# A change to a kernel

A Trainium2 kernel in Tile for eight cores. Each change is traced through the code before it is run; then its result is given, and at the end why.

## The inputs

From the reference program:

~~~python
kernel_name = 'mk_decoder_preln_d1_seqx_r8_a776a7'
~~~

The reference program's inputs, by name, type and shape, before any split over the cores:

~~~text
x: bfloat16 [32, 128, 128]
ctx_1024: bfloat16 [32, 128, 128]
L0_attn_gamma: bfloat16 [128]
L0_attn_beta: bfloat16 [128]
L0_attn_W_qkv: bfloat16 [384, 128]
L0_attn_W_out: bfloat16 [128, 128]
L0_ffn_w_gate: bfloat16 [512, 128]
L0_ffn_w_up: bfloat16 [512, 128]
L0_ffn_w_down: bfloat16 [128, 512]
~~~

## The kernel

This version passes the check below. Parts that the changes do not touch are left out, as marked.

~~~python
import math
import numpy as np
import ml_dtypes
import concourse.bass as bass
import concourse.tile as tile
from concourse import mybir
F32 = mybir.dt.float32
BF = mybir.dt.bfloat16
F16 = mybir.dt.float16
A = mybir.AluOpType
AF = mybir.ActivationFunctionType
AX = mybir.AxisListType
ET = mybir.EngineType
B = 4
S = 128
D = 128
H = 16
HD = 8
EPS = 1e-5
WINDOW = 32
SCALE = 1.0 / float(np.sqrt(HD))
NEG = -1e30
DEN_MAX = 1e30
MAGIC = 1536.0
LNB = float(np.log(127.0 / EPS / 128))
BURN = 0
FILL = 0.95
# ... lines 28 to 73 stand in the diff
    return {"x": sh, "ctx_1024": sh}
def _consts():
    ident = np.eye(128, dtype=np.float32)
    p = np.arange(128)
    hm = ((p[:, None] // 8) % 4 == np.arange(4)[None, :]).astype(np.float32)
    idr = (p[:, None] % 32 == np.arange(32)[None, :]).astype(np.float32)
    k, q = p[None, :] % 64 - 32, p[:, None] % 32
    mask = np.where((k <= q) & (k >= q - WINDOW), 0.0, NEG)
    return np.concatenate([ident, hm, idr, mask], axis=1).astype(ml_dtypes.bfloat16)
# ... lines 83 to 91 stand in the diff
    def pe(self, o):
        k = o["w"][0][2:]
        d, c, a, z, n = next(v for p, v in sorted(self.KINDS.items(), key=lambda x: -len(x[0])) if k.startswith(p))
        f = 0.5 if o["b"] in SPL and k[:2] in ("pg", "pu", "ph", "pd") else 1.0
        return d * f, c * f, a, z, n * f if k[:2] in ("ph", "pd") else n
    def __init__(self, pairs=2):
        self.ops = []
        self.writer = {}
        self.units = {"S": pairs, "P": 7 - 2 * pairs}
        self.avail = {}
        self.touch = {}
    def op(self, eng, dur, fn, r=(), w=(), b=None, bonus=0.0, tch=()):
        deps = set()
        for k in tuple(r) + tuple(w):
            deps.update(self.writer.get(k, ()))
        i = len(self.ops)
        opens = [k for k in w if k[1] == ":" and k not in self.touch]
        for k in tuple(r) + tuple(w) + tuple(tch):
            if k[1] == ":":
                self.touch.setdefault(k, []).append(i)
        for k in w:
            self.writer.setdefault(k, []).append(i)
        t0 = max([self.avail.get(k, 0.0) for k in r], default=0.0)
        alts = eng if isinstance(eng, tuple) else ((eng, dur),)
        self.ops.append(dict(alts=alts, d=min(x[1] for x in alts), fn=fn, deps=deps, b=b, bonus=bonus, t0=t0, opens=opens, i=i, w=tuple(w), flex=isinstance(eng, tuple)))
        return i
# ... lines 118 to 124 left out
    def schedule(self, noise=None, pick=None):
# ... lines 126 to 141 left out
        free = {"G": 2300.0}
# ... lines 143 to 152 left out
        order, start, end, eng = [], [0.0] * n, [0.0] * n, [None] * n
        while ready:
# ... lines 155 to 175 left out
            if e == "PE":
                dw, c, a, z, ns = self.pe(o)
                unit = 66.0 if t >= self.WARM else 107.0
# ... lines 179 to 215 left out
def build(s, V, SC, G, PE, T, PS, send, slow=False):
    op = s.op
    ident = lambda: T("cst")[:, 0:128]
    def cpy(e, out, in_):
        SC.copy(out, in_) if e == "A" else (V if e == "V" else G).tensor_copy(out, in_)
# ... lines 221 to 225 left out
    def prep():
        op("PE", 60, lambda: PE.matmul(PS("P:pgb", [128, 2], F32)[:], T("gb")[:], T("cst")[0:2, 0:2]), ["gb", "cst"], ["P:pgb"], bonus=9000)
        op("V", 75, lambda: V.tensor_copy(T("gbf")[:], PS("P:pgb")[:]), ["P:pgb"], ["gbf"], bonus=9000)
        def f():
            pw = PS("P:pw", [128, 3, 128], BF)
            for t in range(3):
                PE.transpose(pw[:, t, :], T("wqkv")[:, t, :], ident())
        op("PE", 321, f, ["wqkv", "cst"], ["P:pw"], bonus=9000)
        def f(e):
            cpy(e, T("wT").rearrange("d (p t) -> d t p", t=3), PS("P:pw")[:])
        op((("V", 465), ("A", 372)), 0, f, ["P:pw"], ["wT"], bonus=9000)
        op("G", 550, lambda: G.tensor_copy(T("hm")[:], T("cst")[:, 128:132].unsqueeze(2).broadcast_to([128, 4, S])), ["cst"], ["hm"], bonus=9000)
        def f():
            PE.transpose(PS("P:pwo", [128, 128], BF)[:], T("wout")[:], ident())
        op("PE", 107, f, ["wout", "cst"], ["P:pwo"], bonus=2000)
        op((("A", 158), ("V", 131)), 0, lambda e: cpy(e, T("woT")[:], PS("P:pwo")[:]), ["P:pwo"], ["woT"], bonus=2000)
        def f():
            pc = PS("P:pc", [128, B, S], BF)
            for b in range(B):
                PE.transpose(pc[:, b, :], T("ctx")[:, b, :], ident())
        op("PE", 428, f, ["ctx", "cst"], ["P:pc"], bonus=3000)
        op((("A", 478), ("V", 331)), 0, lambda e: cpy(e, T("cT")[:], PS("P:pc")[:]), ["P:pc"], ["cT"], bonus=3000)
        for b in range(B):
            op("G", 250, lambda b=b: G.tensor_copy(T("Vc")[:, b, :, 0:HD], T("ctx")[:, b].rearrange("p (h e) -> p h e", h=H)),
               ["ctx", "Vc0"], [f"Vc{b}"], b=b, bonus=3000)
            op("G", 1110, lambda b=b: G.tensor_tensor(
                T("Km")[:, b], T("cT")[:, b, :].unsqueeze(1).broadcast_to([128, 4, S]),
                T("cst")[:, 128:132].unsqueeze(2).broadcast_to([128, 4, S]), A.mult),
               ["cT", "cst"], [f"Km{b}"], b=b, bonus=3000)
        op("G", 230, lambda: G.tensor_copy(T("idh")[:], ident()), ["cst"], ["idh"], bonus=1000)
# ... lines 256 to 258 left out
        op("PE", 120, lambda: PE.matmul(PS("P:pwm", [128, 4], F32)[:, 0:3], T("onesf")[:], T("wsum")[:]),
           ["wsum0", "wsum1", "wsum2", "onesf"], ["P:pwm"])
        op("V", 75, lambda: V.tensor_scalar(T("wm")[:], PS("P:pwm")[:, 0:3], 1.0 / 65536.0, EPS, A.mult, A.max), ["P:pwm"], ["wm"])
        op("V", 75, lambda: V.reciprocal(T("ws")[:], T("wm")[:]), ["wm"], ["ws"])
        op("G", 230, lambda: G.tensor_scalar(T("cK")[:], T("wm")[:, 0:1], T("wm")[:, 0:1], T("wm")[:, 1:2], A.mult, A.mult), ["wm"], ["cK"])
        op("G", 230, lambda: G.tensor_scalar(T("cK2")[:], T("cK")[:], 1.0 / (127.0 * 127.0), None, A.mult), ["cK"], ["cK2"])
        op("G", 230, lambda: G.tensor_scalar(T("md")[:], T("wm")[:, 2:3], EPS / 127.0, None, A.mult), ["wm"], ["md"])
        for i in range(3):
            op((("V", 323), ("G", 659)), 0, lambda e, i=i: (V if e == "V" else G).tensor_scalar(T(f"wt1_{i}")[:], T(f"wf{i}")[:], T("ws")[:, i:i + 1], MAGIC, A.mult, A.add), [f"wf{i}", "ws"], [f"wt1{i}"])
            op("V", 202, lambda i=i: V.tensor_scalar(T(f"wt2_{i}")[:], T(f"wt1_{i}")[:], MAGIC + 1.0, MAGIC - 1.0, A.min, A.max), [f"wt1{i}"], [f"wt2{i}"])
            def f(i=i):
                pt = PS(f"P:pt{i}", [128, 4, 128], F16)
                for c in range(4):
                    src = T(f"wt2_{i}")[:, c * 128:(c + 1) * 128] if i < 2 else T(f"wt2_{i}").rearrange("d (p c) -> d c p", c=4)[:, c, :]
                    PE.transpose(pt[:, c, :], src, T("idh")[:])
            op("PE", 500, f, [f"wt2{i}", "idh"], [f"P:pt{i}"])
# ... lines 275 to 278 left out
    def rstd(mvn, n, b, scale, bias, post, dur2=94):
        op("A", 188, lambda: SC.activation(T(f"ln{n}{b}", [128, 1], F32)[:], T(f"mv{mvn}{b}")[:, 1:2], AF.Ln, scale=scale, bias=bias()),
           [f"mv{mvn}{b}"], [f"ln{n}{b}"], b)
        op("A", dur2, lambda: SC.activation(T(f"r{n}{b}", [128, 1], F32)[:], T(f"ln{n}{b}")[:], AF.Exp, scale=-0.5, bias=post()),
# ... lines 283 to 285 left out
    def batch(b):
        def o(eng, dur, fn, r, w, tch=()):
            op(eng, dur, fn, r, w, b, tch=tch)
# ... lines 289 to 294 left out
        if slow:
            attn_true_max(1, b, lambda g, j: T("sQm")[32 * g:32 * g + 32, j, :], lambda g, j: T("sk")[32 * g:32 * g + 32, :], BF)
        else:
            o((("V", 223), ("G", 763)), 0, lambda e: (V if e == "V" else G).tensor_scalar(t("xh", [128, D], BF)[:], xb(), mv()[:, 0:1], T("R_two")[:, b:b + 1], A.subtract, A.mult), [f"mva{b}", f"R_two{bs}"], [f"xh{b}"])
            o("PE", 107, lambda: PE.transpose(p("pxt", [128, S], BF)[:], t("xh")[:], ident()), [f"xh{b}", "cst"], [f"P:pxt{b}"])
            o((("V", 252), ("A", 344)), 0, lambda e: V.tensor_scalar(T("xT")[:, b, 32:], p("pxt")[:], T("gbf")[:, 0:1], T("gbf")[:, 1:2], A.mult, A.add) if e == "V"
              else SC.activation(T("xT")[:, b, 32:], p("pxt")[:], AF.Identity, scale=T("gbf")[:, 0:1], bias=T("gbf")[:, 1:2]), [f"P:pxt{b}", "gbf"], [f"xT{b}"])
            def f():
                pq = p("pq", [128, 4, S], F32)
                for n in range(2):
                    PE.matmul(pq[:, n, :], T("wT")[:, n * 128:(n + 1) * 128], T("xT")[:, b, 32:])
                for n in range(2):
                    for h in range(2):
                        PE.matmul(pq[64 * h:64 * h + 64, 2 + n, :], T("xT")[:, b, 64 * n + 32 * h:64 * n + 32 * h + 64], T("wT")[:, 256:384])
            o("PE", 537, f, [f"xT{b}", "wT", "pads"], [f"P:pq{b}"])
# ... lines 310 to 316 stand in the diff
                    r = 32 * g
                    PE.matmul(sp[g // 2][:, g % 2, 0].rearrange("p s j q -> p (s j) q"), T("cst")[r:r + 32, 164:292],
                              T("cst")[r:r + 32, 132:164].unsqueeze(1).broadcast_to([32, 8, 32]), start=True, stop=False)
                for i in range(4):
                    for g in range(4):
                        r = 32 * g
                        h = 64 * (i % 2)
                        PE.matmul(sp[g // 2][h:h + 64, g % 2, 0, i // 2], T("qk")[r:r + 32, b, 1, 32 * i:32 * i + 64],
                                  T("Qm")[r:r + 32, b, :, 32 * i:32 * i + 32], start=False, stop=i >= 2)
            o("PE", 646, f, [f"Qm{b}", "cst"], [f"S:s10{b}", f"S:s11{b}"])
            for gp in range(2):
                o("A", 478, lambda gp=gp: SC.activation(t("P1", [128, 4, 2, 4, 32], BF)[:, 2 * gp:2 * gp + 2].rearrange("p g s j q -> p g (s j q)"),
                                                        PS(f"S:s1{gp}{b}")[:, :, 0].rearrange("p g s j q -> p g (s j q)"), AF.Exp, scale=SCALE),
# ... lines 330 to 343 stand in the diff
        rstd("b", "b", b, 1.0, cb(0), zero)
        o((("V", 256), ("G", 763)), 0, lambda e: (V if e == "V" else G).tensor_scalar(t("xh2", [128, D], BF)[:], t("x1")[:], t("mvb")[:, 0:1], t("rb")[:], A.subtract, A.mult), [f"rb{b}"], [f"xh2{b}"])
        o("PE", 200, lambda: PE.transpose(p("pxt2", [128, S], BF)[:], t("xh2")[:], ident()), [f"xh2{b}"], [f"P:pxt2{b}"])
        o((("V", 131), ("A", 158)), 0, lambda e: cpy(e, t("qT", [128, S], BF)[:], p("pxt2")[:]), [f"P:pxt2{b}"], [f"qT{b}"])
        if slow:
            attn_true_max(2, b, lambda g, j: t("qT")[32 * g:32 * g + 32, :], lambda g, j: T("sKm")[32 * g:32 * g + 32, j, :], F32)
        else:
            def f():
                sp = [PS(f"S:s2{gp}{b}", [128, 2, 4, 128], F32) for gp in range(2)]
                for j in range(4):
                    for g in range(4):
                        r = 32 * g
                        PE.matmul(sp[g // 2][:, g % 2, j, :], T("Km")[r:r + 32, b, j, :], t("qT")[r:r + 32, :])
            o("PE", 535, f, [f"qT{b}", f"Km{b}"], [f"S:s20{b}", f"S:s21{b}"])
            for gp in range(2):
                o("A", 904, lambda gp=gp: SC.activation(t("P2", [128, 4, 4, 128], BF)[:, 2 * gp:2 * gp + 2].rearrange("p g j q -> p (g j q)"),
                                                        PS(f"S:s2{gp}{b}").rearrange("p g j q -> p (g j q)"), AF.Exp, scale=SCALE),
# ... lines 361 to 367 stand in the diff
        o("A", 188, lambda: SC.activation(t("lnc", [128, 1], F32)[:], t("sq2")[:], AF.Ln, scale=1.0 / D ** 3, bias=cb(0)()), [f"sq2{b}"], [f"lnc{b}"])
        o("A", 188, lambda: SC.activation(t("rc", [128, 1], F32)[:], t("lnc")[:], AF.Exp, scale=-0.5, bias=cb(2)()), [f"lnc{b}"], [f"rc{b}"])
        o("V", 203, lambda: V.tensor_reduce(t("am", [128, 1], F32)[:], t("xc")[:], AX.X, A.max, apply_absolute_value=True), [f"xc{b}", "xci"], [f"am{b}"])
        o("V", 75, lambda: V.reciprocal(t("ra", [128, 1], F32)[:], t("am")[:]), [f"am{b}"], [f"ra{b}"])
        o("V", 130, lambda: V.tensor_scalar(t("sq", [128, 1], F32)[:], t("ra")[:], 127.0, t("rc")[:], A.mult, A.min), [f"ra{b}", f"rc{b}"], [f"sq{b}"])
        o((("V", 196), ("G", 339)), 0, lambda e: (V if e == "V" else G).tensor_scalar(t("zq", [128, D], F16)[:], t("xc")[:, 0:D], t("sq")[:], MAGIC, A.mult, A.add), [f"sq{b}"], [f"zq{b}"])
        o("PE", 200, lambda: PE.transpose(p("pzt", [128, S], F16)[:], t("zq")[:], T("idh")[:]), [f"zq{b}", "idh"], [f"P:pzt{b}"])
        o((("V", 131), ("A", 251)), 0, lambda e: addi(e, t("zT", [128, S], BF)[:], p("pzt")[:], -MAGIC, cb(3)()), [f"P:pzt{b}"], [f"zT{b}"])
        o("G", 257, lambda: G.tensor_scalar(t("av", [128, 1], F32)[:], t("am")[:], t("rc")[:], 127.0, A.mult, A.max), [f"am{b}", f"rc{b}"], [f"av{b}"])
        o("G", 257, lambda: G.tensor_scalar(t("c2", [128, 1], F32)[:], t("av")[:], t("av")[:], (EPS / 127.0 ** 2) ** 2, A.mult, A.mult), [f"av{b}"], [f"c2{b}"])
        o("G", 315, lambda: G.tensor_scalar(t("cv", [128, 1], F32)[:], t("c2")[:], t("av")[:], T("cK2")[:], A.mult, A.mult), [f"c2{b}", "cK2"], [f"cv{b}"])
        ue = b in UE
        us = lambda: t("us", [128, 512], F16) if ue else p("pu", [128, 512], F32)
        for i, (lo, hi) in enumerate(((0, 256), (256, 512)) if b in SPL else ((0, 512),)):
            c = lambda m, i=i: f"{m}{i}{b}" if b in SPL else f"{m}{b}"
            k = (hi - lo) / 512.0
            z = slice(lo, hi)
            o("PE", 73 + 427 * k, lambda z=z: PE.matmul(p("pg", [128, 512], F32)[:, z], t("zT")[:], T("wq0")[:, z]), [f"zT{b}", "wq0"], [f"P:pg{b}", c("gk")])
            o("PE", 427 * k, lambda z=z: PE.matmul(p("pu", [128, 512], F32)[:, z], t("zT")[:], T("wq1")[:, z]), [f"zT{b}", "wq1"], [f"P:pu{b}", c("uk")])
# ... lines 387 to 389 left out
            o("V", 68 + (267 if ue else 534) * k, lambda z=z: V.tensor_tensor(t("tt", [128, 512], BF)[:, z], us()[:, z], t("rg")[:, z], A.mult), [c("us") if ue else c("uk"), c("rg")], [c("tt")], [] if ue else [f"P:pu{b}"])
            o("V" if b in SPL else (("V", 335), ("G", 1110)), 68 + 267 * k, lambda e="V", z=z: (V if e == "V" else G).tensor_tensor(t("hh")[:, z], t("tt")[:, z], t("rg")[:, z], A.mult), [c("tt")], [f"hh{b}"])
        o("V", 603, lambda: V.tensor_reduce(t("ha", [128, 1], F32)[:], t("hh")[:], AX.X, A.max, apply_absolute_value=True), [f"hh{b}", "hhi"], [f"ha{b}"])
        o("V", 75, lambda: V.reciprocal(t("ih0", [128, 1], F32)[:], t("ha")[:]), [f"ha{b}"], [f"ih0{b}"])
        o("V", 130, lambda: V.tensor_scalar(t("ih", [128, 1], F32)[:], t("ih0")[:], t("cv")[:], 127.0, A.min, A.mult), [f"ih0{b}", f"cv{b}"], [f"ih{b}"])
        o("G", 233, lambda: G.tensor_scalar(t("sd0", [128, 1], F32)[:], t("ha")[:], t("cv")[:], 1.0, A.mult, A.max), [f"ha{b}", f"cv{b}"], [f"sd0{b}"])
        o("G", 233, lambda: G.tensor_scalar(t("sd", [128, 1], F32)[:], t("sd0")[:], T("md")[:], None, A.mult), [f"sd0{b}", "md"], [f"sd{b}"])
        def tr(cs):
            pht = p("pht", [128, 512], F16)
            for c in cs:
                PE.transpose(pht[:, c * 128:(c + 1) * 128], t("hq")[:, c * 128:(c + 1) * 128], T("idh")[:])
        def dn(cs):
            pd = p("pd", [128, D], F32)
            for c in cs:
                PE.matmul(pd[:], t("hT")[:, c * 128:(c + 1) * 128], T("wq2")[:, c * 128:(c + 1) * 128], start=c == 0, stop=c == 3)
        for i, (lo, hi) in enumerate(((0, 256), (256, 512)) if b in SPL else ((0, 512),)):
            c = lambda m, i=i: f"{m}{i}{b}" if b in SPL else f"{m}{b}"
            k = (hi - lo) / 512.0
            z = slice(lo, hi)
            cs = range(lo // 128, hi // 128)
            o("V", 129 + 134 * k, lambda z=z: V.tensor_scalar(t("hq", [128, 512], F16)[:, z], t("hh")[:, z], t("ih")[:], MAGIC, A.mult, A.add), [f"ih{b}"], [c("hq")])
            o("PE", 73 + 427 * k, lambda cs=cs: tr(cs), [c("hq")], [f"P:pht{b}", c("hk")])
            o((("V", 65 + 266 * k), ("A", 143 + 428 * k)), 0, lambda e, z=z: addi(e, t("hT", [128, 512], BF)[:, z], p("pht")[:, z], -MAGIC, cb(3)()), [c("hk")], [c("hT")], [f"P:pht{b}"])
            o("PE", 22 + 428 * k, lambda cs=cs: dn(cs), [c("hT"), "wq2"], [f"P:pd{b}"])
        o("V", 263, lambda: V.scalar_tensor_tensor(T("smine")[:] if slow else T("mine")[:, b], p("pd")[:], t("sd")[:], t("x2")[:], A.mult, A.add), [f"P:pd{b}", f"sd{b}"], [f"mine{b}"])
        o("G", 200, lambda: send(b), [f"mine{b}"], [f"sent{b}"])
    def pv(n, b, P, v, vk, odt):
        t = lambda m, *a: T(f"{m}{b}", *a)
        p = lambda m, *a: PS(f"P:{m}{b}", *a)
        def f(half):
# ... lines 420 to 427 stand in the diff
    s.avail.update(x0=2120, cst=2780, wqkv=3480, x1=4300, gb=3500, ctx=5050, wout=5300, wf0=5600, wf1=6000, wf2=6400)
    def ln1():
        for b in range(B):
            op("V", 202, lambda b=b: V.bn_stats(T(f"sta{b}", [128, 6], F32)[:], T("x")[:, b, :]), ["x0" if b == 0 else "x1"], [f"sta{b}"], b)
            op("V", 75, lambda b=b: V.bn_aggr(T("mva")[:, b, :], T(f"sta{b}")[:]), [f"sta{b}"], [f"mva{b}"], b)
        allmv = [f"mva{b}" for b in range(B)]
        for n, sl, mk, b in (("0", slice(0, 1), ["mva0"], 0), ("1", slice(1, B), allmv[1:], 1)):
            op("A", 188, lambda sl=sl: SC.activation(T("lna2")[:, sl], T("mva")[:, sl, 1], AF.Ln, scale=1.0 + EPS, bias=cb(1)()), mk, ["lna2_" + n], b)
            op("A", 94, lambda sl=sl: SC.activation(T("R_two")[:, sl], T("lna2")[:, sl], AF.Exp, scale=-0.5), ["lna2_" + n], ["R_two" + n], b)
        op("A", 188, lambda: SC.activation(T("lna1")[:], T("mva")[:, :, 1], AF.Ln, bias=cb(0)()), allmv, ["lna1"], 0, -4000)
        op("A", 94, lambda: SC.activation(T("R_one")[:], T("lna1")[:], AF.Exp, scale=-0.5), ["lna1"], ["R_one"], 0, -4000)
        op("G", 233, lambda: G.tensor_tensor(T("nm0")[:], T("mva")[:, :, 0], T("R_one")[:], A.mult), ["R_one"], ["nm0"], 0)
        op("G", 233, lambda: G.tensor_scalar(T("nm")[:], T("nm0")[:], -1.0, None, A.mult), ["nm0"], ["nm"], 0)
        op("G", 233, lambda: G.tensor_scalar(T("p1")[:], T("R_one")[:], 1.0, None, A.add), ["R_one"], ["p1"], 0)
    def attn_true_max(n, b, q, k, odt):
        def f():
            if n == 1:
                pv_ = PS(f"P:tv{b}", [128, 128], F32)
                PE.matmul(pv_[:], T("sxT")[:], T("wT")[:, 256:384])
                V.tensor_copy(T("tm_v", [128, D], BF)[:], pv_[:])
            vals = (lambda h: T("tm_v")[:, HD * h:HD * h + HD]) if n == 1 else (lambda h: T("sctx")[:, HD * h:HD * h + HD])
            sc = T("tm_s", [128, 4, 128], F32)
            mx = T("tm_m", [128, 4, 1], F32)
            pr = T("tm_p", [128, 4, 128], BF)
            pT = T("tm_t", [128, 4, 128], BF)
            den = T("tm_d", [128, H, 1], F32)
            rec = T("tm_r", [128, H, 1], F32)
            ov = T("tm_o", [128, H, HD], F32)
            for g in range(4):
                ps = PS(f"P:ts{n}{g}{b}", [128, 4, 128], F32)
                for j in range(4):
                    PE.matmul(ps[:, j, :], q(g, j), k(g, j))
                if n == 1:
                    V.tensor_tensor(sc[:], ps[:], T("tm_k")[:].unsqueeze(1).broadcast_to([128, 4, 128]), A.add)
                else:
                    V.tensor_copy(sc[:], ps[:])
                V.tensor_reduce(mx[:], sc[:], AX.X, A.max)
                V.tensor_tensor(sc[:], sc[:], mx[:].broadcast_to([128, 4, 128]), A.subtract)
                SC.activation(pr[:], sc[:], AF.Exp, scale=SCALE)
                V.tensor_reduce(den[:, 4 * g:4 * g + 4, :], pr[:], AX.X, A.add)
                pt = PS(f"P:tt{n}{g}{b}", [128, 4, 128], BF)
                for j in range(4):
                    PE.transpose(pt[:, j, :], pr[:, j, :], ident())
                V.tensor_copy(pT[:], pt[:])
                po = PS(f"P:to{n}{g}{b}", [128, 4, HD], F32)
                for j in range(4):
# ... lines 474 to 480 stand in the diff
        rv = lambda: T("recs").rearrange("p a h -> p (a h)")
        op("V", 210, lambda: V.tensor_scalar(T("in1")[:], rv(), 1.0 / DEN_MAX, None, A.is_ge), rk, ["in1"], bonus=-3000)
        op("V", 290, lambda: V.scalar_tensor_tensor(T("in2")[:], rv(), DEN_MAX, T("in1")[:], A.is_le, A.mult, accum_out=T("okp")[:]), ["in1"], ["okp"], bonus=-3000)
        op("PE", 100, lambda: PE.matmul(PS("P:pok", [1, 1], F32)[:], T("okp")[:], T("onesf")[:, 0:1]), ["okp"], ["P:pok"], bonus=-3000)
        op((("V", 75), ("A", 100)), 0, lambda e: cpy(e, T("ok")[:], PS("P:pok")[:]), ["P:pok"], ["ok"], bonus=-3000)
        op("G", 200, lambda: send(B), ["ok"], ["sentok"], bonus=-3000)
    if not slow:
        prep()
        ln1()
    for b in range(1 if slow else B):
        batch(b)
    if not slow:
        guard()
def kernel(tc: tile.TileContext, ins: dict, outs: list) -> None:
    nc = tc.nc
    V, SC, G, PE = nc.vector, nc.scalar, nc.gpsimd, nc.tensor
# ... lines 497 to 503 left out
    ):
        tiles, psum = {}, {}
        def T(name, shape=None, dt=None):
            if name not in tiles:
                tiles[name] = sb.tile(shape, dt, name=name)
            return tiles[name]
# ... lines 510 to 518 left out
        every = T("every", [64, B, 8, 2 * D], BF)
        mine = T("mine", [128, B, D], BF)
        x = T("x", [128, B, D], BF)
        ctx = T("ctx", [128, B, D], BF)
# ... lines 523 to 525 left out
        wf = [T(f"wf{i}", [128, 512], BF) for i in range(3)]
        gb = T("gb", [2, 128], BF)
        for n, sh, dt in (("gbf", [128, 2], F32), ("wT", [128, 384], BF), ("woT", [128, 128], BF),
                          ("cT", [128, B, S], BF), ("Km", [128, B, 4, S], BF), ("idh", [128, 128], F16), ("junk", [128, 512], BF),
                          ("spin", [128, 512], BF), ("wsum", [128, 3], F32), ("wm", [128, 3], F32), ("ws", [128, 3], F32), ("cK", [128, 1], F32),
                          ("cK2", [128, 1], F32), ("md", [128, 1], F32), ("cbias", [128, 4], F32), ("recs", [128, 2 * B, H], F32), ("in1", [128, 2 * B * H], F32), ("in2", [128, 2 * B * H], F32),
# ... lines 532 to 538 stand in the diff
            T(f"wt2_{i}", [128, 512], F16)
            T(f"wq{i}", [128, 512], BF)
        for b in range(B):
            T(f"xc{b}", [128, D + 1], F32)
            T(f"hh{b}", [128, 513], BF)
        xin = ins["x"][:, :, :].rearrange("b p d -> p b d")
# ... lines 545 to 557 left out
        V.memset(T("spin")[:], 0.0)
        V.memset(cbias[:, 0:1], EPS)
        V.memset(cbias[:, 1:2], EPS * EPS)
        V.memset(cbias[:, 2:3], LNB)
        V.memset(cbias[:, 3:4], -MAGIC)
# ... lines 563 to 570 stand in the diff
            G.memset(T(f"hh{b}")[:, 512:513], 1e-30)
        flags = T("oks")
        with tc.manual_schedule(engines={ET.PE, ET.DVE, ET.Activation, ET.Pool, ET.SP}):
            with tc.collective(replica_groups=[list(range(8))], shared_outs=[every[:], flags[:]], sems=B + 1) as cc:
                incs = {}
                def send(b):
                    if b == B:
                        incs[b] = cc.remote_dma_broadcast_einops(flags[:], T("ok")[:], remote_sem=cc.sems[b], repeat="R p f -> S p (R f)")
                    else:
                        incs[b] = cc.remote_dma_broadcast_einops(every[:, b], mine[:, b], remote_sem=cc.sems[b], repeat="R (p t) f -> S p R (t f)", sizes=dict(t=2))
                build(s, V, SC, G, PE, T, PS, send)
                nm = s.names()
                order, start, end = s.schedule([PRIO.get(k, 0) for k in nm], [PICK.get(k) for k in nm])
# ... lines 584 to 595 left out
                ov = out[:, :, :].rearrange("(r b) (p t) d -> b p r (t d)", b=B, t=2)
                for b in sorted(range(B), key=lambda b: end[s.writer[f"mine{b}"][0]]):
                    cc.wait_inc(cc.sems[b], incs[b], acquire=[every[:, b]])
                    nc.sync.dma_start(out=ov[b], in_=every[:, b])
                cc.wait_inc(cc.sems[B], incs[B], acquire=[flags[:]])
# ... lines 601 to 603 left out
        with tc.If(nbad > 0):
            T("tm_k", [128, 128], BF)
            nc.sync.dma_start(out=T("tm_k")[:], in_=kdram[:])
            again = T("again", [64, B, 8, 2 * D], BF)
            s2 = Sched()
            s2.bank_of = {}
            psum.clear()
            build(s2, V, SC, G, PE, T, PS2, lambda b: None, slow=True)
            srcs = (("xT", T("xT")[:, :, 32:], [128, S], BF), ("k", T("qk")[:, :, 1, 32:], [128, S], BF), ("Qm", T("Qm")[:], [128, 4, S], BF),
                    ("Km", T("Km")[:], [128, 4, S], BF), ("ctx", ctx[:], [128, D], BF), ("res", T("res")[:], [128, D], F32))
            for n, _, sh, dt in srcs:
                T("s" + n, sh, dt)
            T("smine", [128, D], BF)
            with tc.For_i(0, B, 1) as i:
                for n, src, sh, dt in srcs:
                    V.tensor_copy(T("s" + n)[:].unsqueeze(1), src[:, bass.ds(i, 1)])
                for o in s2.ops:
                    o["fn"](o["alts"][0][0]) if o["flex"] else o["fn"]()
                V.tensor_copy(mine[:, bass.ds(i, 1)], T("smine")[:].unsqueeze(1))
            with tc.collective(replica_groups=[list(range(8))], shared_outs=[again[:]], sems=B) as cc:
                incs = [cc.remote_dma_broadcast_einops(again[:, b], mine[:, b], remote_sem=cc.sems[b], repeat="R (p t) f -> S p R (t f)", sizes=dict(t=2)) for b in range(B)]
                for b in range(B):
                    cc.wait_inc(cc.sems[b], incs[b], acquire=[again[:, b]])
                    nc.sync.dma_start(out=ov[b], in_=again[:, b])
~~~

## The check

Each version is built for the chip and then run in the instruction-level simulator with its race detector on. The run must end, and the outputs must be finite and agree with the reference within bounds. A version can fail by a data race, a semaphore race, a deadlock, NaN or inf, wrong values, a read of memory that it has not written, or a refusal by the build. The simulator fills memory that was never written with NaN and refuses most reads of bytes that still belong to an earlier tile. Tile gives a tile its slot at its first write; tiles of one tag take their slots in the order in which the code first writes them, while other ready work may be reordered; a deadlock over slots is found when the kernel is built.

## Change 1, to the kernel above

~~~diff
--- before.py
+++ after.py
@@ -28,46 +28,51 @@
 UE = (0, 1, 2)
 SPL = (3,)
 PRIO = {
-    "P:pgb": 14164, "gbf": -16874, "P:pw": 3473, "wT": 33691, "hm": 5409, "P:pwo": 19787, "woT": 18428, "P:pc": 27104, "cT": 48900, "Vc0": 7756,
-    "Km0": 7645, "Vc1": 15300, "Km1": 4008, "Vc2": 28370, "Km2": 19244, "Vc3": 32532, "Km3": 4220, "idh": 23569, "wsum0": -6005, "wsum1": 6452,
-    "wsum2": 11741, "P:pwm": -34949, "wm": -6147, "ws": 11141, "cK": -16772, "cK2": 11402, "md": -12323, "wt10": -3961, "wt20": 9569, "P:pt0": 7976,
-    "wq0": -11487, "wt11": -14660, "wt21": 3476, "P:pt1": -2531, "wq1": -5096, "wt12": -14721, "wt22": -32972, "P:pt2": -36176, "wq2": -6295,
-    "sta0": 38099, "mva0": 1841, "sta1": 16305, "mva1": 5158, "sta2": 17792, "mva2": 21904, "sta3": 25386, "mva3": -2354, "lna2_0": 5763,
-    "R_two0": 18738, "lna2_1": 5735, "R_two1": 1930, "lna1": 9810, "R_one": 23538, "nm0": 18253, "nm": 47494, "p1": 20753, "xh0": 8359,
-    "P:pxt0": 22005, "xT0": 16225, "P:pq0": 17108, "qk0": 13345, "Qm0": -6249, "Vx0": 6933, "S:s100": 10578, "P100": 24029, "P110": 50741,
-    "res0": 20571, "P:po10": 15459, "P:po10#1": 6185, "rec10": 9859, "on10": 14855, "P:pot0": 26817, "oT0": 6598, "P:px10": 39026, "x10": 16963,
-    "stb0": 903, "mvb0": 18961, "lnb0": -7732, "rb0": 34934, "xh20": 18313, "P:pxt20": 28894, "qT0": 28391, "S:s200": 16704, "P200": 46331,
-    "P210": 4081, "P:po20": 20337, "P:po20#1": 39822, "rec20": 6162, "on20": 2405, "x20": 20993, "stc0": 17704, "mvc0": 19761, "lnc0": 12482,
-    "rc0": 8865, "xc0": 35399, "am0": 19690, "ra0": 21361, "sq0": 7843, "zq0": 16279, "P:pzt0": 7478, "zT0": 23252, "av0": 14660, "c20": 15818,
-    "cv0": 6869, "P:pg0": 25709, "P:pu0": 4595, "rg0": 34129, "tt0": 17724, "hh0": 19494, "ha0": 29967, "ih00": 31239, "ih0": -1320, "hq0": 41437,
-    "sd00": 15439, "sd0": 26168, "P:pht0": -4072, "hT0": 22434, "P:pd0": 51736, "mine0": -7683, "sent0": 33714, "xh1": 11957, "P:pxt1": 34647,
-    "xT1": -2663, "P:pq1": 38747, "qk1": -4454, "Qm1": -4965, "Vx1": 26186, "S:s101": 14451, "P101": 41124, "P111": 22375, "res1": -15180,
-    "P:po11": 11541, "P:po11#1": -3071, "rec11": 21030, "on11": -22439, "P:pot1": 11885, "oT1": 9542, "P:px11": 28255, "x11": 15127, "stb1": 1757,
-    "mvb1": 29331, "lnb1": 18281, "rb1": 6933, "xh21": 11222, "P:pxt21": 17989, "qT1": 16138, "S:s201": -1792, "P201": 31762, "P211": 1610,
-    "P:po21": 22669, "P:po21#1": 15132, "rec21": 14212, "on21": -3091, "x21": 10567, "stc1": -457, "mvc1": 5745, "lnc1": -23537, "rc1": 2246,
-    "xc1": 8104, "am1": 10448, "ra1": -5068, "sq1": 24585, "zq1": -14854, "P:pzt1": 622, "zT1": 4076, "av1": -5848, "c21": -253, "cv1": -18847,
-    "P:pg1": 8405, "P:pu1": -5367, "rg1": 19265, "tt1": 96, "hh1": -6734, "ha1": 14865, "ih01": -17331, "ih1": -388, "hq1": 4788, "sd01": 5646,
-    "sd1": 21741, "P:pht1": 7678, "hT1": -20511, "P:pd1": 24480, "mine1": 2876, "sent1": 29036, "xh2": 2279, "P:pxt2": 23236, "xT2": 49932,
-    "P:pq2": 15703, "qk2": 30820, "Qm2": 8001, "Vx2": 8174, "S:s102": 2058, "P102": 35642, "P112": 15536, "res2": 26842, "P:po12": -3997,
-    "P:po12#1": -6491, "rec12": 15341, "on12": 15134, "P:pot2": 7027, "oT2": 18619, "P:px12": 2893, "x12": 12546, "stb2": -5100, "mvb2": 2873,
-    "lnb2": -3458, "rb2": 18486, "xh22": 9453, "P:pxt22": 12374, "qT2": -22918, "S:s202": 7220, "P202": 8903, "P212": -7653, "P:po22": 17194,
-    "P:po22#1": 13832, "rec22": 18476, "on22": 98, "x22": 1270, "stc2": 948, "mvc2": 10324, "lnc2": -24616, "rc2": -4544, "xc2": 16143, "am2": 8211,
-    "ra2": -10564, "sq2": 28038, "zq2": -4720, "P:pzt2": -4795, "zT2": 11866, "av2": 6530, "c22": 1204, "cv2": 15941, "P:pg2": 6118, "P:pu2": -8460,
-    "rg2": 18046, "tt2": 3010, "hh2": 6145, "ha2": -1542, "ih02": -1312, "ih2": 3532, "hq2": 15311, "sd02": 33802, "sd2": 30746, "P:pht2": -15957,
-    "hT2": 18929, "P:pd2": 29830, "mine2": -15578, "sent2": 6336, "xh3": 4737, "P:pxt3": 20460, "xT3": -5649, "P:pq3": -4068, "qk3": 2451,
-    "Qm3": 1784, "Vx3": 5024, "S:s103": 8263, "P103": -8125, "P113": 21457, "res3": -8247, "P:po13": -26485, "P:po13#1": -18962, "rec13": 4115,
-    "on13": -5447, "P:pot3": -1141, "oT3": 7093, "P:px13": -17909, "x13": -15581, "stb3": -1612, "mvb3": -239, "lnb3": 3911, "rb3": 15845,
-    "xh23": -10544, "P:pxt23": -3002, "qT3": 15627, "S:s203": 17708, "P203": 40525, "P213": 19073, "P:po23": 4635, "P:po23#1": 15323, "rec23": 11513,
-    "on23": -17214, "x23": 15210, "stc3": 6937, "mvc3": -1521, "lnc3": -4486, "rc3": 525, "xc3": 3884, "am3": 23482, "ra3": 11178, "sq3": 18118,
-    "zq3": 20002, "P:pzt3": 3067, "zT3": 23163, "av3": 26199, "c23": 5683, "cv3": 14658, "P:pg3": 24481, "P:pu3": 17925, "rg3": 44165, "tt3": 15441,
-    "hh3": 12184, "ha3": 7666, "ih03": 36457, "ih3": 16437, "hq3": 24459, "sd03": 12938, "sd3": 30864, "P:pht3": 29119, "hT3": 17099, "P:pd3": 28059,
-    "mine3": 9679, "sent3": 51296,
+    "P:pgb": 969927, "gbf": 963582, "P:pw": 385269, "wT": 978793, "hm": 109982, "P:pwo": 1102070, "woT": 30322, "P:pc": 771668, "cT": 481069,
+    "Vc0": 682684, "Km0": 895579, "Vc1": -138159, "Km1": 699336, "Vc2": 883667, "Km2": 720676, "Vc3": 510776, "Km3": 450212, "idh": 263314,
+    "wsum0": -112610, "wsum1": 1034035, "wsum2": 388852, "P:pwm": 1636563, "wm": 211689, "ws": 505783, "cK": 496520, "cK2": 790194, "md": 675610,
+    "wt10": 121156, "wt20": 549939, "P:pt0": 248462, "wq0": 322457, "wt11": 34563, "wt21": 1639990, "P:pt1": 219372, "wq1": 515372, "wt12": 780130,
+    "wt22": 497484, "P:pt2": -306117, "wq2": -73234, "sta0": 452530, "mva0": 1182133, "sta1": 253791, "mva1": 727289, "sta2": 703603, "mva2": -365127,
+    "sta3": 371597, "mva3": -162949, "lna2_0": 989836, "R_two0": 133434, "lna2_1": 416696, "R_two1": 830555, "lna1": 681503, "R_one": 519790,
+    "nm0": 573657, "nm": 850036, "p1": 1431251, "xh0": 693702, "P:pxt0": 650550, "xT0": 240653, "P:pq0": 1084048, "qk0": 732882, "Qm0": 492900,
+    "Vx00": 700092, "Vx10": 713155, "S:s100": 471288, "P100": 410598, "P110": -23498, "res0": 1156993, "P:po10": 603799, "P:po10#1": 592113,
+    "rec10": 772112, "on10": 1399149, "P:pot0": 341289, "oT0": -585166, "P:px10": 1032557, "x10": 57217, "stb0": 550099, "mvb0": 600222,
+    "lnb0": 771275, "rb0": 196199, "xh20": 647168, "P:pxt20": 1127674, "qT0": 1048076, "S:s200": 1408493, "P200": 662657, "P210": -29769,
+    "P:po20": 61287, "P:po20#1": 686144, "rec20": 1464365, "on20": 658115, "x20": 529942, "xc0": 922722, "sq20": 1400787, "lnc0": 388747,
+    "rc0": 136367, "am0": 876412, "ra0": 1123775, "sq0": 1373336, "zq0": 334289, "P:pzt0": 40146, "zT0": 710802, "av0": 915879, "c20": -153808,
+    "cv0": 216155, "P:pg0": 616238, "P:pu0": -745485, "rg0": 451355, "us0": 1437080, "tt0": 623032, "hh0": 1138711, "ha0": 477251, "ih00": 40884,
+    "ih0": 539715, "sd00": 267199, "sd0": 188603, "hq0": 102395, "P:pht0": 575810, "hT0": 1149380, "P:pd0": 143161, "mine0": 693296, "sent0": 681743,
+    "xh1": 1104975, "P:pxt1": 733078, "xT1": 979211, "P:pq1": 830226, "qk1": 1205921, "Qm1": 1106098, "Vx01": -694077, "Vx11": 1104764,
+    "S:s101": 835364, "P101": 919249, "P111": 806940, "res1": 615273, "P:po11": 742676, "P:po11#1": 1150746, "rec11": -449396, "on11": -85413,
+    "P:pot1": 309579, "oT1": 686147, "P:px11": 678298, "x11": -143249, "stb1": 177267, "mvb1": 613071, "lnb1": 1247873, "rb1": 642023, "xh21": 509949,
+    "P:pxt21": 356445, "qT1": 371745, "S:s201": 272909, "P201": 411297, "P211": 834015, "P:po21": 516863, "P:po21#1": 892245, "rec21": 72423,
+    "on21": 356532, "x21": 492088, "xc1": 791921, "sq21": 154118, "lnc1": 584617, "rc1": 222361, "am1": 44502, "ra1": 661323, "sq1": 336528,
+    "zq1": 785135, "P:pzt1": 790792, "zT1": 526167, "av1": 382003, "c21": 484973, "cv1": 1282798, "P:pg1": 520004, "P:pu1": -192183, "rg1": -308140,
+    "us1": 832864, "tt1": 855374, "hh1": 643895, "ha1": 685022, "ih01": 674905, "ih1": 755831, "sd01": 1328183, "sd1": 506358, "hq1": 249961,
+    "P:pht1": 949103, "hT1": -33192, "P:pd1": 505443, "mine1": 685982, "sent1": 629861, "xh2": 912387, "P:pxt2": 1157729, "xT2": 723750,
+    "P:pq2": 526573, "qk2": 419352, "Qm2": -34456, "Vx02": 529523, "Vx12": 935062, "S:s102": 320338, "P102": 1110052, "P112": 530373, "res2": 700986,
+    "P:po12": 895926, "P:po12#1": 844764, "rec12": 536528, "on12": 844258, "P:pot2": 326614, "oT2": -312759, "P:px12": 976226, "x12": -51064,
+    "stb2": 411928, "mvb2": 155110, "lnb2": 883814, "rb2": 89133, "xh22": 181209, "P:pxt22": 743073, "qT2": 1007420, "S:s202": 321212, "P202": 388030,
+    "P212": 1059898, "P:po22": 633818, "P:po22#1": 239842, "rec22": -27036, "on22": 332236, "x22": 207674, "xc2": 1094128, "sq22": 308054,
+    "lnc2": 686204, "rc2": 523497, "am2": -47563, "ra2": 997895, "sq2": 468361, "zq2": 183627, "P:pzt2": 782075, "zT2": 756858, "av2": 158280,
+    "c22": 402474, "cv2": -382748, "P:pg2": 854187, "P:pu2": 1198829, "rg2": 473017, "us2": 93018, "tt2": 859420, "hh2": 304914, "ha2": 397439,
+    "ih02": 944485, "ih2": 1510174, "sd02": 618677, "sd2": -67129, "hq2": -26836, "P:pht2": 420648, "hT2": 579083, "P:pd2": 841121, "mine2": 719873,
+    "sent2": 1714592, "xh3": 981198, "P:pxt3": 448506, "xT3": 1043986, "P:pq3": 352708, "qk3": 1073944, "Qm3": 267633, "Vx03": -6527, "Vx13": -134046,
+    "S:s103": 1159933, "P103": 474267, "P113": 577453, "res3": 292431, "P:po13": 1211904, "P:po13#1": 292641, "rec13": 761964, "on13": 694746,
+    "P:pot3": 206214, "oT3": 582308, "P:px13": 315789, "x13": 1128646, "stb3": 8010, "mvb3": 342138, "lnb3": 155315, "rb3": 1117043, "xh23": 365279,
+    "P:pxt23": 653878, "qT3": -318018, "S:s203": 233553, "P203": -101326, "P213": -109935, "P:po23": 330504, "P:po23#1": 487454, "rec23": 358138,
+    "on23": 722212, "x23": 1002963, "xc3": 782949, "sq23": -85886, "lnc3": 754682, "rc3": 859594, "am3": 1626731, "ra3": 737126, "sq3": 372748,
+    "zq3": 706503, "P:pzt3": 1182950, "zT3": 609958, "av3": 780368, "c23": 476906, "cv3": 468662, "P:pg3": 406237, "P:pu3": 1001412, "rg03": 771228,
+    "tt03": 238019, "hh3": -752123, "P:pg3#1": 206022, "P:pu3#1": 1326314, "rg13": 837728, "tt13": 825962, "hh3#1": 1003148, "ha3": 470220,
+    "ih03": 495267, "ih3": 723866, "sd03": 313658, "sd3": 587131, "hq03": 815961, "P:pht3": 1473900, "hT03": 463097, "P:pd3": -508934, "hq13": 173396,
+    "P:pht3#1": -42296, "hT13": -99727, "P:pd3#1": 680901, "mine3": 754968, "sent3": 1318942, "in1": 405016, "okp": 489227, "P:pok": -85947,
+    "ok": -657732, "sentok": 540511,
 }
 PICK = {
-    "woT": "V", "cT": "V", "wq0": "V", "wq1": "V", "wq2": "V", "xT0": "V", "Vx0": "A", "oT0": "V", "xh20": "V", "qT0": "V", "x20": "V", "xc0": "G",
-    "hh0": "V", "oT1": "V", "xh21": "G", "x21": "G", "xc1": "G", "zq1": "G", "zT1": "A", "hh1": "V", "hT1": "A", "xh2": "V", "xT2": "V", "Vx2": "A",
-    "oT2": "V", "xh22": "G", "x22": "G", "xc2": "G", "zq2": "G", "zT2": "A", "hh2": "V", "hT2": "V", "xh3": "V", "xT3": "A", "Vx3": "A", "oT3": "V",
-    "xh23": "V", "xc3": "G", "hh3": "V",
+    "wT": "A", "woT": "V", "wq0": "V", "wt11": "G", "wt12": "G", "wq2": "V", "xh0": "V", "Vx00": "V", "Vx10": "A", "oT0": "V", "qT0": "V", "xc0": "V",
+    "zq0": "V", "zT0": "V", "hh0": "G", "hT0": "A", "xh1": "V", "xT1": "V", "Vx01": "A", "oT1": "V", "qT1": "V", "zq1": "G", "hT1": "A", "xh2": "G",
+    "xT2": "V", "Vx02": "V", "hT2": "A", "xh3": "V", "Vx03": "A", "Vx13": "A", "oT3": "A", "xh23": "V", "zq3": "G", "zT3": "A", "hT03": "V",
+    "ok": "A",
 }
 def input_shard_spec():
     sh = (("core_a", "core_b", "hbm"), None, None)
@@ -83,9 +88,9 @@
 GOOD = float(128 * 2 * B * H)
 class Sched:
     LAT = {"PE": 200.0}
-    WARM, TICK, DUTY, SWITCH = 5000.0, 3413.0, 3300.0, 109.0
+    WARM, TICK, DUTY, SWITCH = 5000.0, 3413.0, 3450.0, 109.0
     KINDS = {"pw": (197, 384, 0, 0, 6), "pgb": (27, 0, 0, 0, 2), "pxt": (66, 128, 0, 0, 2), "pq": (330, 512, 0, 3, 12), "s1": (373, 768, 1, 2, 40),
-             "po1": (205, 40, 4, 4, 64), "pot": (66, 128, 0, 0, 2), "px1": (66, 128, 0, 0, 2), "s2": (264, 512, 1, 1, 32), "po2": (130, 72, 0, 0, 16),
+             "po1": (170, 144, 4, 4, 32), "pot": (150, 128, 5, 5, 8), "px1": (66, 128, 0, 0, 2), "s2": (264, 512, 1, 1, 32), "po2": (130, 72, 0, 0, 16),
              "pzt": (66, 128, 0, 0, 2), "pg": (263, 512, 0, 0, 2), "pu": (263, 512, 0, 0, 2), "pht": (264, 512, 0, 0, 8), "pd": (264, 512, 0, 0, 8),
              "pt": (264, 512, 0, 0, 8), "pc": (264, 512, 0, 0, 8), "pwo": (66, 128, 0, 0, 2), "pwm": (110, 0, 0, 0, 2), "pok": (66, 0, 0, 0, 2)}
     FETCH = 3650.0
@@ -310,7 +315,10 @@
             o("A", 265, lambda: SC.copy(T("qk")[:, b, :, 32:], p("pq")[:, 0:2, :]), [f"P:pq{b}"], [f"qk{b}"])
             o("V", 335, lambda: V.tensor_tensor(T("Qm")[:, b], T("qk")[:, b, 0, 32:].unsqueeze(1).broadcast_to([128, 4, S]), T("hm")[:], A.mult),
               [f"qk{b}", "hm"], [f"Qm{b}"])
-            o((("A", 265), ("V", 331)), 0, lambda e: cpy(e, T("Vx")[:, b, :, :, 0:HD], p("pq")[:, 2:4, :].rearrange("p s (h e) -> p s h e", h=H)), [f"P:pq{b}", "Vx0"], [f"Vx{b}"])
+            for r in range(2):
+                z = slice(64 * r, 64 * r + 64)
+                o((("A", 265), ("V", 331)), 0, lambda e, r=r, z=z: cpy(e, T("Vx")[z, b, :, :, r, 0:HD], p("pq")[z, 2:4, :].rearrange("p s (h e) -> p s h e", h=H)),
+                  [f"P:pq{b}", "Vx0"], [f"Vx{r}{b}"])
             def f():
                 sp = [PS(f"S:s1{gp}{b}", [128, 2, 2, 2, 4, 32], F32) for gp in range(2)]
                 for g in range(4):
@@ -330,14 +338,24 @@
                   [f"S:s1{gp}{b}"], [f"P1{gp}{b}"])
             o("G", 421, lambda: G.tensor_scalar(T("res")[:, b], xb(), T("p1")[:, b:b + 1], T("nm")[:, b:b + 1], A.mult, A.add), ["nm", "p1"], [f"res{b}"])
             def pv1(po, h):
-                for par in range(2):
-                    for sl in range(2):
-                        i = 2 * sl + par
-                        PE.matmul(po[32 * i:32 * i + 32, h, :], t("P1")[64 * par:64 * par + 64, h // 4, sl, h % 4, :],
-                                  T("Vx")[64 * par:64 * par + 64, b, sl, h, :])
-            pv("1", b, "P1", pv1, f"Vx{b}", BF)
-        o("PE", 200, lambda: PE.transpose(p("pot", [128, S], BF)[:], t("on1").rearrange("p h e -> p (h e)"), ident()), [f"on1{b}"], [f"P:pot{b}"])
-        o((("V", 131), ("A", 158)), 0, lambda e: cpy(e, t("oT", [128, S], BF)[:], p("pot")[:]), [f"P:pot{b}"], [f"oT{b}"])
+                for sl in range(2):
+                    z = 64 * (h // 8) + 32 * sl
+                    PE.matmul(po[z:z + 32, 2 * (h % 8):2 * (h % 8) + 2, :], t("P1")[:, h // 4, sl, h % 4, :], T("Vx")[:, b, sl, h])
+            pv("1", b, "P1", pv1, (f"Vx0{b}", f"Vx1{b}"), BF)
+        def f():
+            if slow:
+                PE.transpose(p("pot", [128, S], BF)[:], T("son1").rearrange("p h e -> p (h e)"), ident())
+                return
+            for r in range(2):
+                for h in range(0, 128, 64):
+                    PE.transpose(p("pot", [128, S], BF)[h:h + 64, 64 * r:64 * r + 64], t("on1").rearrange("p (h r) e -> p r h e", r=2)[h:h + 64, r],
+                                 ident()[h:h + 64, h:h + 64])
+        def g(e):
+            q = p("pot")
+            cpy(e, t("oT", [128, S], BF)[:] if slow else t("oT", [128, S], BF).rearrange("p (s r q) -> p s r q", s=2, r=2),
+                q[:] if slow else q.rearrange("p (r s q) -> p s r q", s=2, r=2))
+        o("PE", 250, f, [f"on1{b}"], [f"P:pot{b}"])
+        o((("V", 131), ("A", 158)), 0, g, [f"P:pot{b}"], [f"oT{b}"])
         o("PE", 200, lambda: PE.matmul(p("px1", [128, D], F32)[:], t("oT")[:], T("woT")[:]), [f"oT{b}", "woT"], [f"P:px1{b}"])
         o("V", 202, lambda: V.tensor_tensor(t("x1", [128, D], F32)[:], p("px1")[:], T("sres")[:] if slow else T("res")[:, b], A.add), [f"P:px1{b}", f"res{b}"], [f"x1{b}"])
         stats(lambda: t("x1")[:], "b", b, [f"x1{b}"])
@@ -361,7 +379,7 @@
                   [f"S:s2{gp}{b}"], [f"P2{gp}{b}"])
             def pv2(po, h):
                 PE.matmul(po[:, h, :], t("P2")[:, h // 4, h % 4, :], T("Vc")[:, b, h, :])
-            pv("2", b, "P2", pv2, f"Vc{b}", F32)
+            pv("2", b, "P2", pv2, (f"Vc{b}",), F32)
         o("V", 204, lambda: V.scalar_tensor_tensor(t("x2", [128, D], F32)[:], t("on2").rearrange("p h e -> p (h e)"), 1.0, t("x1")[:], A.mult, A.add, accum_out=t("sx", [128, 1], F32)[:]), [f"on2{b}"], [f"x2{b}"])
         o((("V", 196), ("G", 763)), 0, lambda e: (V if e == "V" else G).tensor_scalar(t("xc")[:, 0:D], t("x2")[:], float(D), t("sx")[:], A.mult, A.subtract), [f"x2{b}"], [f"xc{b}"])
         o("A", 293, lambda: SC.activation(t("xsq", [128, D], BF)[:], t("xc")[:, 0:D], AF.Square, accum_out=t("sq2", [128, 1], F32)[:]), [f"xc{b}"], [f"sq2{b}"])
@@ -420,8 +438,8 @@
             po = p(f"po{n}", [128, H, HD + 1], F32)
             for h in range(8 * half, 8 * half + 8):
                 v(po, h)
-        op("PE", 250, lambda: f(0), [f"{P}0{b}", vk], [f"P:po{n}{b}"], b)
-        op("PE", 250, lambda: f(1), [f"{P}1{b}", vk], [f"P:po{n}{b}"], b)
+        op("PE", 250, lambda: f(0), [f"{P}0{b}", *vk], [f"P:po{n}{b}"], b)
+        op("PE", 250, lambda: f(1), [f"{P}1{b}", *vk], [f"P:po{n}{b}"], b)
         op("V", 165, lambda: V.reciprocal(T("recs")[:, 2 * b + int(n) - 1, :].unsqueeze(2), p(f"po{n}")[:, :, HD:HD + 1]), [f"P:po{n}{b}"], [f"rec{n}{b}"], b)
         op("V", 202, lambda: V.tensor_tensor(t(f"on{n}", [128, H, HD], odt)[:], p(f"po{n}")[:, :, 0:HD], T("recs")[:, 2 * b + int(n) - 1, :].unsqueeze(2).broadcast_to([128, H, HD]), A.mult),
            [f"P:po{n}{b}", f"rec{n}{b}"], [f"on{n}{b}"], b)
@@ -474,7 +492,7 @@
                     PE.matmul(po[:, j, :], pT[:, j, :], vals(4 * g + j))
                 V.tensor_copy(ov[:, 4 * g:4 * g + 4, :], po[:])
             V.reciprocal(rec[:], den[:])
-            V.tensor_tensor(T(f"on{n}{b}", [128, H, HD], odt)[:], ov[:], rec[:].broadcast_to([128, H, HD]), A.mult)
+            V.tensor_tensor(T("son1" if n == 1 else f"on{n}{b}", [128, H, HD], odt)[:], ov[:], rec[:].broadcast_to([128, H, HD]), A.mult)
         op("V", 0, f, [], [f"on{n}{b}"], b)
     def guard():
         rk = [f"rec{n}{b}" for n in "12" for b in range(B)]
@@ -532,7 +550,7 @@
                           ("okp", [128, 1], F32), ("ok", [1, 1], F32), ("oks", [1, 8], F32), ("bad", [1, 8], F32), ("nbad", [1, 1], mybir.dt.int32), ("onesf", [128, 128], F32), ("mva", [128, B, 2], F32),
                           ("lna1", [128, B], F32), ("lna2", [128, B], F32), ("R_one", [128, B], F32), ("R_two", [128, B], F32),
                           ("nm", [128, B], F32), ("nm0", [128, B], F32), ("p1", [128, B], F32),
-                          ("hm", [128, 4, 128], BF), ("xT", [128, B, 160], BF), ("qk", [128, B, 2, 160], BF), ("Qm", [128, B, 4, S], BF), ("res", [128, B, D], F32), ("Vx", [128, B, 2, H, HD + 1], BF), ("Vc", [128, B, H, HD + 1], BF)):
+                          ("hm", [128, 4, 128], BF), ("xT", [128, B, 160], BF), ("qk", [128, B, 2, 160], BF), ("Qm", [128, B, 4, S], BF), ("res", [128, B, D], F32), ("Vx", [128, B, 2, H, 2, HD + 1], BF), ("Vc", [128, B, H, HD + 1], BF)):
             T(n, sh, dt)
         for i in range(3):
             T(f"wt1_{i}", [128, 512], F16)
@@ -563,8 +581,11 @@
         G.memset(T("onesf")[:], 1.0)
         G.memset(T("xT")[:, :, 0:32], 0.0)
         G.memset(T("qk")[:, :, :, 0:32], 0.0)
-        G.memset(T("Vx")[:, :, :, :, HD:HD + 1], 1.0)
-        G.memset(T("Vx")[0:32, :, 0, :, HD:HD + 1], 0.0)
+        V.memset(T("Vx")[0:64, :, :, :, 1], 0.0)
+        G.memset(T("Vx")[64:128, :, :, :, 0], 0.0)
+        G.memset(T("Vx")[0:64, :, :, :, 0, HD:HD + 1], 1.0)
+        G.memset(T("Vx")[64:128, :, :, :, 1, HD:HD + 1], 1.0)
+        G.memset(T("Vx")[0:32, :, 0, :, 0, HD:HD + 1], 0.0)
         G.memset(T("Vc")[:, :, :, HD:HD + 1], 1.0)
         for b in range(B):
             G.memset(T(f"xc{b}")[:, D:D + 1], 1e-30)
~~~

### Trace

**Step 1. The hunks.**
- `PRIO`/`PICK`: new priorities and engine picks. Keys `Vx{b}` become `Vx0{b}`/`Vx1{b}`; keys such as `us0`, `sq20`, `rg03` appear.
- `Sched`: `DUTY` 3300 to 3450; the cost rows `po1` and `pot` change.
- `Vx` copy: one copy becomes two, over partition halves `z`, into slot `r`.
- `pv1`: four matmuls per head over 64 rows become two over 128 rows; the layout of `po` changes.
- `f`/`g`: one 128x128 transpose becomes four 64x64, and the copy to `oT` permutes columns. The slow path reads `son1`.
- `pv`: `vk` becomes a tuple. `attn_true_max` writes `son1`.
- `Vx` tile gets an extra dimension of 2; the memsets are redone.

**Step 2. Priorities, picks, costs.** Each printed pick names an engine its op offers: `wT` "A" (V or A), `wt11` "G", `hh0` "G" (b=0 is not in `SPL`), `Vx00` "V" with `Vx10` "A", `hT03` "V", `ok` "A". Missing keys fall back through `PRIO.get(k, 0)`. `pot0` still matches prefix `pot`, and `po10` matches `po1`. These numbers alter order and modelled time, not the `deps` computed in `op`. Where `DUTY` is used lies in left-out lines, so its effect, now that it exceeds `TICK` 3413, cannot be traced.

**Step 3. Key names.** Could `Vx0` now collide with a written key? For b=0 the writers are `Vx00` and `Vx10`; the read `"Vx0"` finds no writer printed and adds no dep. The consumers list `*vk` = `Vx00, Vx10`, and pv2 gives the one-tuple `(f"Vc{b}",)`, so no string is unpacked into letters.

**Step 4. Is every byte of Vx written before PE reads it?** The read is `T("Vx")[:, b, sl, h]`, i.e. [128, 2, 9], 18 contiguous elements.
- Partitions 0-63, slot 0: columns 0-7 from the copy r=0, column 8 from `memset(...[0:64, :, :, :, 0, HD:HD + 1], 1.0)`. Slot 1: all nine from `V.memset(T("Vx")[0:64, :, :, :, 1], 0.0)`.
- Partitions 64-127, slot 0: all nine zero from the G memset. Slot 1: the copy r=1 and the ones memset.

Nothing is left as NaN. The pad denominator is next: keys of sl=0, par=0 come from `xT` columns 0..63, of which 0..31 are padding, hence partitions 0-31, sl 0, slot 0. `Vx[0:32, :, 0, :, 0, HD:HD+1] = 0.0` hits exactly those, after the ones memset on the same engine and on partitions owned by the same Q7 cores.

The memset patterns have partition plus [4, 2, 16, 9], strides 576, 288, 18, 1: four free dims, and the outer three merge into one. The 4-D operand form holds them.

**Step 5. The two Vx copies.** `pq` is [128, 4, 128] F32, 2 KiB, one bank. For b=0, V reads partitions 0-63 while A reads 64-127. Can this collide? The halves are quadrants 0-1 and 2-3, and the Trainium skill's page "PSUM — Partial Sum Buffer" says that different quadrants of one bank may be accessed together. A also reads all partitions for `qk`, on the same bank; Tile orders two engines on one bank of a tensor. Shapes: out [64, 2, 16, 8] against `pq[z, 2:4, :]` as [64, 2, 16, 8]. They agree, and the start partition is 0 or 64.

**Step 6. pv1 by hand.** `P1` partition 64·par + key, index [g, sl, j, q], holds query block 2·sl+par, as `h = 64 * (i % 2)` and `i // 2` in the score matmul show. h=0, sl=0: z=0, output `po[0:32, 0:2, :]`, lhsT [128, 32], rhs [128, 2, 9]. Column r sums only partitions of half r because the other half meets zeros: r=0 gives block 0, r=1 block 1. h=7, sl=1: z=32, columns 14:16. h=8, sl=0: z=64, columns 0:2. h=15, sl=1: z=96, columns 14:16. All 128 partitions and all 16x9 columns are written.

Half 0 uses heads 0-7, g 0-1, which `P10` fills; half 1 uses `P11`. Could zero times something be NaN? `P1` is fully written (the mask matmul covers 128 partitions) and exp of -1e30 scaled is 0, so the products are finite unless exp overflows, which the reciprocal range test in `guard` is there to catch. Every matmul uses all 128 rows, so no pair comes from different row tiles; column tiles start at 0, 32, 64, 96. The outputs are disjoint and none accumulates, so cleared written-bits lose nothing.

**Step 7. Normalisation.** `rec1` and `on1` act per (partition, column), columns now meaning (hh, r). The shapes [128, 16, 8] are unchanged, and `recs` keeps 16 entries, so the count `GOOD` still holds.

**Step 8. The transposes.** `on1` viewed "p (h r) e -> p r h e" and sliced `[h:h + 64, r]` is [64, 8, 8]: partition 32·s+q, elements hh·8+e. The output `pot[h:h+64, 64r:64r+64]` has row h + 8·hh + e, which equals head·8+e since h=64 means heads 8-15. Columns are 64r+32s+q. `g` reads pot as (r s q) and writes oT as (s r q), column 64s+32r+q = 32·(2s+r)+q, the query index. Rows match `woT`'s (h e).

Is the operand legal? In and identity both start at partition h (0 or 64); bf16 output is bf16, 64 even columns starting at byte 0 or 128, so pairs stay aligned. The h=0 and h=64 transposes are different row tiles in one bank, but they write partitions 0-63 and 64-127. The same skill page measures the collision only in one bank x quadrant, and the removed pv1 did this too (rows 64·par into quadrants 2·sl+par). A three-dimensional data operand of `transpose` is new; nothing printed forbids it, and 64 elements match 64 rows.

**Step 9. Slow path.** `attn_true_max` makes `son1` with [128, H, HD] before `f` reads `T("son1")` in the same traced order. `g` takes the plain `q[:]`. Query order there is natural, so no permutation is wanted. `on2` keeps its name.

**Step 10. Space.** `Vx` grows from 2304 to 4608 bytes per partition, `son1` adds 256. The total cannot be formed from the printed lines; the growth is about 2.5 KiB.

**Step 11. Weighing.** No written-before-read gap, wrong index or unordered access was found. The riskiest access is the strided 64x64 transpose into permuted columns, closed by `q.rearrange("p (r s q) -> p s r q", s=2, r=2)`. What remains open is the builder's view of the three-dimensional transpose operand and the unseen scheduler lines. The forecast is a pass.

Verdict before the run: it passes the check (chance of passing: 87 in 100).

### Result

The version was refused by the build.

~~~text
AssertionError: matmul: the stationary operand (lhsT) lowers to [[128, 64], [16, 8], [1, 8]], which must be a [K, M] pattern with exactly one free dimension (got 3 dims including the partition dim); slice or rearrange lhsT so its free dims merge (the compiler back end: "RHS AP can only have one free dimension")
~~~

## Trying a fix

The message names the stationary operand. In `f` that is the data operand of the 64x64 transposes: `t("on1").rearrange("p (h r) e -> p r h e", r=2)[h:h + 64, r]`. `on1` is [128, 16, 8], so a partition row is 128 elements. Fixing `r` leaves 8 columns 16 elements apart, each a run of 8: `[[128, 64], [16, 8], [1, 8]]`. Runs of 8 at step 16 cannot merge, and one free dimension is required. The slow branch and the old transpose merge (h e) into one run. A repair can store each half's eight heads side by side. Since `pv1` chooses the `po` columns and normalisation keeps their order, writing column 8r + h % 8 there suffices, without reordering `on1` afterwards. The other printed stationary operands have one free dimension.

~~~diff
--- before.py
+++ after.py
@@ -341,5 +341,5 @@
                 for sl in range(2):
                     z = 64 * (h // 8) + 32 * sl
-                    PE.matmul(po[z:z + 32, 2 * (h % 8):2 * (h % 8) + 2, :], t("P1")[:, h // 4, sl, h % 4, :], T("Vx")[:, b, sl, h])
+                    PE.matmul(po.rearrange("p (r h) e -> p h r e", r=2)[z:z + 32, h % 8], t("P1")[:, h // 4, sl, h % 4, :], T("Vx")[:, b, sl, h])
             pv("1", b, "P1", pv1, (f"Vx0{b}", f"Vx1{b}"), BF)
         def f():
@@ -349,5 +349,5 @@
             for r in range(2):
                 for h in range(0, 128, 64):
-                    PE.transpose(p("pot", [128, S], BF)[h:h + 64, 64 * r:64 * r + 64], t("on1").rearrange("p (h r) e -> p r h e", r=2)[h:h + 64, r],
+                    PE.transpose(p("pot", [128, S], BF)[h:h + 64, 64 * r:64 * r + 64], t("on1").rearrange("p h e -> p (h e)")[h:h + 64, 64 * r:64 * r + 64],
                                  ident()[h:h + 64, h:h + 64])
         def g(e):
~~~

Each transpose now reads 64 contiguous elements of `on1`, one free dimension, with head order unchanged inside each half. The `pv1` output stays [32, 2, 9] but its two runs of nine lie 72 elements apart; all 16 columns are still written once and nothing accumulates, so cleared written-bits cost nothing. No tile grows. Remaining risks are the builder's view of that strided output and a later fault, in space or ordering, that the refusal hid. Chance of passing: 85 in 100.

The patched version passed the check.

The run confirms the patch as a whole; neither hunk was tested alone, and the patched version was not run on a chip. The patch cures the fault: each transpose still gets one half's eight heads, now as one run, and no order is added. It gives up the contiguous 18-element output of each `pv1` matmul. Permuting the columns in the `V.tensor_tensor` that writes `on1` would be another place to mend.

## Why change 1 failed

The rule that decides is the build's own: a stationary operand is a [K, M] pattern with exactly one free dimension. It reaches a transpose because that computes `in.T @ identity`, as the Trainium skill's page "TensorE: Matmul & The Clock Gate" states, so the data is the stationary operand. Before the change, the columns of `on1` stood in head order and the whole row was transposed, which merged to step 1.

On a chip. The build refuses this version, so no program exists and nothing reaches a chip.

The trace in hindsight. Step 8 found the very operand and computed its shape, [64, 8, 8], then let it go with "nothing printed forbids it, and 64 elements match 64 rows". The absence of a rule was taken as permission, and an element count stood in for legality.

The printed code held a contrast: every other transposed or stationary operand has a single free dim after merging, including the strided `T(f"wt2_{i}").rearrange("d (p c) -> d c p", c=4)[:, c, :]`, which is one dim at step 4. `on1` was the only one with two.

Step 11 ranked this transpose as the riskiest access but closed it with the `rearrange` in `g`, a line about the copy out of `pot`, which has no bearing on the input's pattern. It did name the builder's view of the three-dimensional operand as open, but it left the question there and forecast a pass without writing out the pattern. The recounts in steps 4, 6 and 10 stand for the failing version; in the patched version the column order of `po` in steps 6 and 7 becomes (r, hh).

To carry over. When a change permutes or subsets the stationary operand of a matmul or the data operand of a TensorE transpose, which is also stationary, write its lowered [step, count] list: outside `perf_mode=DoubleRow` it needs one free dimension after merging, which one stride satisfies and a strided group of runs does not.
